# A change to a kernel

A Trainium2 kernel in raw Bass. Each change is traced through the code before it is run; then its result is given, and at the end why.

## The inputs

From the reference program:

~~~python
kernel_name = 'mk_adaln_d1_jaxref_r8_c30d81'
~~~

The reference program's inputs, by name, type and shape:

~~~text
L0_attn_hidden_states: float32 [16, 256, 256]
L0_attn_q_w: float32 [2048, 256]
L0_attn_q_b: float32 [2048]
L0_attn_k_w: float32 [2048, 256]
L0_attn_k_b: float32 [2048]
L0_attn_v_w: float32 [2048, 256]
L0_attn_v_b: float32 [2048]
L0_attn_a_w: float32 [16, 256]
L0_attn_a_b: float32 [16]
L0_attn_b_w: float32 [16, 256]
L0_attn_b_b: float32 [16]
L0_attn_og_w: float32 [2048, 256]
L0_attn_o_w: float32 [256, 2048]
L0_attn_o_b: float32 [256]
L0_ffn_gate_w: float32 [16, 256]
L0_ffn_w13: float32 [16, 352, 256]
L0_ffn_w2: float32 [16, 256, 176]
L0_ffn_sw13: float32 [704, 256]
L0_ffn_sw2: float32 [256, 352]
L0_c: float32 [16, 256]
L0_wmod: float32 [256, 1536]
~~~

## The kernel

This version passes the check below. Parts that the changes do not touch are left out, as marked.

~~~python
import concourse.bass as bass
from concourse import mybir
from contextlib import ExitStack
FP32 = mybir.dt.float32
F32R = mybir.dt.float32r
ALU = mybir.AluOpType
ACT = mybir.ActivationFunctionType
AX = mybir.AxisListType
P = 128
H = 256
KC = H // P
B = 16
# ... lines 13 to 19 left out
NH = 16
HG = 4
NG = NH // HG
CH = 64
E = 16
TOPK = 6
I = 176
IS = 2 * I
ER = P // E
ME = I // ER
# ... lines 30 to 43 left out
def heads(ap):
    return ap.rearrange("p (h d) -> p h d", d=P)
def one(ap, i, width=1):
    return ap[bass.ds(i, width)]
def prepare_weights(nc, q_w, k_w, v_w, og_w, o_w, w13, w2, sw13, sw2, ident, head_scr, tile_scr):
    ctx = ExitStack()
    with ctx:
        sb = lambda name, shape, dt=FP32: ctx.enter_context(nc.sbuf_tensor(name, shape, dt))
        sem = lambda name: ctx.enter_context(nc.semaphore(name))
        nat = [sb(f"w_nat{b}", [P, 5, H]) for b in range(2)]
        stage = [sb(f"w_stage{b}", [P, 2, HW_], F32R) for b in range(2)]
        bank = [[ctx.enter_context(nc.psum_tensor(f"w_bank{b}_{j}", [P, 512], FP32)) for j in range(3)]
# ... lines 56 to 67 left out
        block = ctx.enter_context(nc.Block())
        @block.sync
        def _(sp):
# ... lines 71 to 93 left out
            def load_tile(m, b):
                for j in range(2):
                    sp.dma_start(nat[b][:, j, :],
                                 w13[:, bass.ds(m * ER + j * I, ER), :]).then_inc(loaded[b], 16)
# ... lines 98 to 123 left out
        def _(pool):
            pool.memset(sw2_nat[:, :, IS:], 0.0).then_inc(padded, 1)
            pool.wait_ge(w2_loaded, 48)
            def copy_cols(m, b):
                after(pool, turned, NH + m - 1)
                pool.tensor_copy(w2_cols[b][:, :, :].rearrange("p c (e r) -> p c e r", e=E),
                                 w2_nat[:, :, :, bass.ds(m * ER, ER)]).then_inc(cols_copied, 1)
# ... lines 131 to 139 left out
        def _(pe):
            def turn_head(r, use, b):
# ... lines 142 to 144 left out
                for j in range(5):
                    for c in range(KC):
                        at = j * H + c * P
                        mm = pe.transpose(bank[b][at // 512][:, at % 512:at % 512 + P],
                                          nat[b][:, j, c * P:(c + 1) * P], ident)
                mm.then_inc(turned, 1)
            def turn_tile(m, loads, b):
# ... lines 152 to 165 left out
                for c in range(KC):
                    mm = pe.transpose(bank[b][1][:, c * P:(c + 1) * P], cols[c], ident)
                mm.then_inc(turned, 1)
# ... lines 169 to 213 left out
def modulation(nc, c, wmod, o_b, b_w, gate_w, b_b, ident, k):
    ctx = ExitStack()
    with ctx:
        sb = lambda name, shape: ctx.enter_context(nc.sbuf_tensor(name, shape, FP32))
        pb = lambda name: ctx.enter_context(nc.psum_tensor(name, [P, 512], FP32))
        sem = lambda name: ctx.enter_context(nc.semaphore(name))
# ... lines 220 to 223 left out
        turned_ps, mod_ps = pb("m_turned_ps"), pb("m_mod_ps")
# ... lines 225 to 227 left out
        block = ctx.enter_context(nc.Block())
# ... lines 229 to 243 left out
        def _(pe):
            pe.wait_ge(c_ready, 1)
            for j in range(3):
                for h in range(KC):
                    src = silu_c[:, h * P:(h + 1) * P] if j == 0 else narrow[:, j, h * P:(h + 1) * P]
                    at = (j * KC + h) * B
                    mm = pe.transpose(turned_ps[:, at:at + B], src, ident[0:B, 0:B])
            mm.then_inc(t_ready, 1)
            pe.wait_ge(t_copied, 1)
            for w in range(6 * KC):
                for h in range(KC):
                    mm = pe.matmul(parts[:, w, :], wmod_sb[:, h, w * P:(w + 1) * P], silu_t[:, h, :],
                                   start=(h == 0), stop=(h == KC - 1))
            mm.then_inc(mod_ready, 1)
        @block.vector
        def _(dve):
# ... lines 260 to 272 left out
            for w in (GA, GB):
                m, s = k.mod[:, w * KC:(w + 1) * KC, :], k.sign[:, :, :]
                dve.wait_ge(gained, steps)
                dve.tensor_scalar(s, m, 0.0, 2.0, ALU.is_ge, ALU.mult).then_inc(gained, 1)
                dve.wait_ge(gained, steps + 1)
                dve.scalar_tensor_tensor(out=m, in0=m, scalar=-1.0, in1=m, op0=ALU.mult, op1=ALU.max)\
# ... lines 279 to 282 left out
                dve.scalar_tensor_tensor(out=m, in0=s, scalar=-1.0, in1=m, op0=ALU.add, op1=ALU.mult)\
# ... lines 284 to 286 left out
            for h in range(KC):
                dve.tensor_scalar(k.ga_ob[:, h, :], k.mod[:, GA * KC + h, :], k.o_b[:, h:h + 1], None, ALU.mult)\
                   .then_inc(gained, 1)
            dve.wait_ge(gained, steps + KC)
def normalize_inputs(nc, x, ident, k, h_scr):
    ctx = ExitStack()
    with ctx:
        sb = lambda name, shape, dt=FP32: ctx.enter_context(nc.sbuf_tensor(name, shape, dt))
        sem = lambda name: ctx.enter_context(nc.semaphore(name))
# ... lines 296 to 305 left out
        turned_ps = [[ctx.enter_context(nc.psum_tensor(f"n_turned{b}_{c}", [P, 512], FP32)) for c in range(KC)]
                     for b in range(2)]
        beta_ps = [ctx.enter_context(nc.psum_tensor(f"n_beta{b}", [P, 512], FP32)) for b in range(2)]
# ... lines 309 to 315 left out
        block = ctx.enter_context(nc.Block())
# ... lines 317 to 339 left out
        def _(dve):
# ... lines 341 to 346 left out
            def normalize(s, b):
                dve.wait_ge(rstd_done, s + 1)
                after(dve, turned, s - 1)
                for t in range(TS):
                    i = dve.tensor_scalar(xn[b][:, t, :], x_in[b][:, t, :], mean_var[b][:, t, 0:1],
                                          rstd[b][:, t:t + 1], ALU.subtract, ALU.mult)
# ... lines 353 to 360 left out
            def finish(s, b):
# ... lines 362 to 368 left out
                dve.tensor_tensor(z, beta_ps[b][:, 0:TS * NH].rearrange("p (t h) -> p t h", h=NH),
                                  k.b_b[:, :].unsqueeze(1).broadcast_to([P, TS, NH]), ALU.add).then_inc(z_done, 1)
# ... lines 371 to 390 left out
            dve.scalar_tensor_tensor(out=soft[0][:, :], in0=z_all[:, :], scalar=-1.0, in1=z_all[:, :],
                                     op0=ALU.mult, op1=ALU.min).then_inc(softened, 1)
# ... lines 393 to 397 left out
            dve.wait_ge(softened, 5)
            dve.reciprocal(soft[0][:, :], soft[0][:, :]).then_inc(softened, 1)
            dve.wait_ge(softened, 6)
            dve.tensor_tensor(soft[1][:, :], soft[1][:, :], soft[0][:, :], ALU.mult).then_inc(softened, 1)
            dve.wait_ge(softened, 7)
            dve.tensor_tensor(soft[2][:, :], soft[2][:, :], soft[1][:, :], ALU.subtract).then_inc(softened, 1)
            dve.wait_ge(softened, 8)
            dve.scalar_tensor_tensor(out=k.beta[:, :, :].rearrange("p t h -> p (t h)"), in0=z_all[:, :], scalar=0.0,
                                     in1=soft[2][:, :], op0=ALU.max, op1=ALU.add).then_inc(softened, 1)
            dve.wait_ge(softened, 9)
        @block.gpsimd
        def _(pool):
            def root(s, b):
                pool.wait_ge(eps_added, s + 1)
                after(pool, xn_done, s - 1)
                pool.tensor_tensor(rstd[b][:, :], var_eps[b][:, :], k.minus_half[:, 0:TS], ALU.pow)\
                    .then_inc(rstd_done, 1)
            root(0, 0)
            root(1, 1)
            with pool.Fori(1, NS // 2) as j:
                for b in range(2):
                    root(2 * j + b, b)
        @block.tensor
        def _(pe):
            def turn(s, b):
                pe.wait_ge(xn_done, s + 1)
                after(pe, modulated, s - 1)
                for c in range(KC):
                    for t in range(TS):
                        mm = pe.transpose(turned_ps[b][c][:, t * P:(t + 1) * P], xn[b][:, t, c * P:(c + 1) * P], ident)
                mm.then_inc(turned, 1)
            def project(s, b):
                pe.wait_ge(modulated, s + 1)
                after(pe, z_done, s - 1)
                for t in range(TS):
                    for c in range(KC):
                        mm = pe.matmul(beta_ps[b][:, t * NH:(t + 1) * NH], h_f[b][:, c, t, :], k.b_wt[:, c, :],
                                       start=(c == 0), stop=(c == KC - 1))
                mm.then_inc(beta_done, 1)
            def both(s, b):
                turn(s, b)
                project(s, b)
            both(0, 0)
            both(1, 1)
            with pe.Fori(1, NS // 2) as j:
                for b in range(2):
                    both(2 * j + b, b)
        @block.scalar
        def _(act):
            def modulate(s, use, b):
                act.wait_ge(turned, s + 1)
                after(act, lo_done, s - 1)
                after(act, beta_done, s - 1)
                for c in range(KC):
                    for j in range(BS):
                        n = TS // BS
                        at = s * BS + j
                        i = act.activation(h_f[b][:, c, j * n:(j + 1) * n, :].rearrange("p t n -> p (t n)"),
                                           turned_ps[b][c][:, j * L:(j + 1) * L], ACT.Identity,
                                           bias=k.mod[:, SA * KC + c, bass.ds(at, 1)],
                                           scale=k.mod[:, CA * KC + c, bass.ds(at, 1)])
                i.then_inc(modulated, 1)
                act.wait_ge(modulated, s + 1)
                after(act, stored[b], 16 * use)
                for c in range(KC):
                    i = act.activation(stage[b][:, :, 0, c, :], h_f[b][:, c, :, :], ACT.Copy)
                i.then_inc(hi_done, 1)
            modulate(0, 0, 0)
            modulate(1, 0, 1)
            with act.Fori(1, NS // 2) as j:
                for b in range(2):
                    modulate(2 * j + b, j, b)
            act.wait_ge(softened, 1)
            act.activation(soft[1][:, :], soft[0][:, :], ACT.Exp).then_inc(softened, 1)
            act.wait_ge(softened, 3)
            act.activation(soft[2][:, :], soft[0][:, :], ACT.Ln).then_inc(softened, 1)
def attention(nc, q_b, k_b, v_b, ident, k, head_scr, h_scr, acc):
    ctx = ExitStack()
    with ctx:
        sb = lambda name, shape, dt=FP32: ctx.enter_context(nc.sbuf_tensor(name, shape, dt))
# ... lines 478 to 483 stand in the diff
        h_t = sb("h_t", [P, TS, 2, KC, P], F32R)
        bias = sb("a_bias", [P, 3, NH * P])
        raw = [[sb(f"{n}_sb{b}", [P, HG * P]) for b in range(2)] for n in "qkv"]
        squares = sb("squares", [P, 2, HG * P])
        sumsq = [sb(f"sumsq{b}", [P, 2 * HG]) for b in range(2)]
        guarded = [sb(f"guarded{b}", [P, 2 * HG]) for b in range(2)]
# ... lines 490 to 502 stand in the diff
        h_loaded = [sem(f"h_loaded{t}") for t in range(TS)]
        projected = [sem(f"{n}_projected") for n in "qkv"]
        biased = [sem(f"{n}_biased") for n in "qkv"]
        gate_projected, gate_ready = sem("gate_projected"), sem("gate_ready")
        q_squared, k_squared, summed, guard_done, inverted = (sem("q_squared"), sem("k_squared"), sem("summed"),
                                                              sem("guard_done"), sem("inverted"))
        q_scaled, scale_done, v_scaled = sem("q_scaled"), sem("v_scale_done"), sem("v_scaled")
        q_turned, k_turned, qt_copied, kt_copied = sem("q_turned"), sem("k_turned"), sem("qt_copied"), sem("kt_copied")
        scored, masked, attended, gated_done = sem("scored"), sem("masked"), sem("attended"), sem("gated_done")
        hi_done, lo_done = sem("gated_hi_done"), sem("gated_lo_done")
        out_projected = [sem(f"out_projected{c}") for c in range(KC)]
        added = [sem(f"added{c}") for c in range(KC)]
        Q, K, V = range(3)
        ORDER = [(w, 0) for w in (Q, K, V)] + [("gate", h) for h in range(HG)] + \
                [(w, t) for t in range(1, TS) for w in (Q, K, V)]
        def bank_of(what, t):
            return proj_ps[ORDER.index((what, t)) % 2]
        def bank_free(eng, i, what, t):
            at = ORDER.index((what, t)) - 2
            before, u = ORDER[at]
            j = i if at >= 0 else i - 1
            if before == "gate":
                after(eng, gate_ready, HG * j + u + 1)
            else:
                after(eng, biased[before], TS * j + u + 1)
        def iterations(eng, run, last=True):
            run(0)
            with eng.Fori(1, N) as i:
                run(i)
        block = ctx.enter_context(nc.Block())
        @block.sync
        def _(sp):
            for j, src in enumerate((q_b, k_b, v_b)):
                sp.dma_start(bias[:, j, :], src.rearrange("(a n) -> a n", a=1).partition_broadcast(P)
                             .rearrange("p a n -> p (a n)")).then_inc(bias_loaded, 16)
            def load_h(n, t):
                sp.dma_start(f32(h_t[:, t, :, :, :]).rearrange("p s c n -> p (s c n)"),
                             h_scr[bass.ds(n, 1)].rearrange("t p n -> (t p) n")).then_inc(h_loaded[t], 16)
            def load_qkv(g):
                sp.dma_start(f32(w_qkv[:, g % 2, :, :, :]).rearrange("p h s n -> p (h s) n"),
                             head_scr[g * HG:(g + 1) * HG, :, :, 0:QKVW].rearrange("h s p n -> p (h s) n"))\
                  .then_inc(qkv_loaded, 16)
            def load_gate(g):
                sp.dma_start(f32(w_gate[:, :, :, :]).rearrange("p h s n -> p (h s) n"),
                             head_scr[g * HG:(g + 1) * HG, :, :, QKVW:QKVW + H].rearrange("h s p n -> p (h s) n"))\
                  .then_inc(gate_w_loaded, 16)
            def load_out(g):
                sp.dma_start(f32(w_out[:, :, :, :]).rearrange("p h s n -> p (h s) n"),
                             head_scr[g * HG:(g + 1) * HG, :, :, QKVW + H:HW_].rearrange("h s p n -> p (h s) n"))\
                  .then_inc(out_w_loaded, 16)
            def refill(i, s_next, t):
                if t == 0:
                    sp.wait_ge(gate_projected, HG * (i + 1))
                sp.wait_ge(projected[V], TS * i + t + 1)
                load_h(s_next * TS + t, t)
            load_qkv(0)
            for t in range(TS):
                load_h(t, t)
            load_gate(0)
            load_out(0)
            for g in range(NG):
                first = g * NS
                for t in range(TS):
                    refill(first, 1, t)
                if g > 0:
                    sp.wait_ge(out_projected[KC - 1], first)
                    load_out(g)
                if g + 1 < NG:
                    sp.wait_ge(qkv_loaded, 16 * (g + 1))
                    load_qkv(g + 1)
                with sp.Fori(1, NS - 1) as s:
                    for t in range(TS):
                        refill(first + s, s + 1, t)
                if g + 1 < NG:
                    last = first + NS - 1
                    for t in range(TS):
                        refill(last, 0, t)
                        if t == 0:
                            load_gate(g + 1)
        @block.tensor
        def _(pe):
            def split_product(out, pairs):
                n = 3 * len(pairs)
                for j, ((w_hi, w_lo), (x_hi, x_lo)) in enumerate(pairs):
                    for m, (w, y) in enumerate(((w_hi, x_hi), (w_lo, x_hi), (w_hi, x_lo))):
                        mm = pe.matmul(out, w, y, start=(j == 0 and m == 0), stop=(3 * j + m == n - 1))
                return mm
            def project(i, t, what):
                g = i // NS
                if what == Q:
                    pe.wait_ge(h_loaded[t], 16 * (i + 1))
                    if t == 0:
                        pe.wait_ge(qkv_loaded, 16 * (g + 1))
                bank_free(pe, i, what, t)
                w = w_qkv[:, bass.ds(g % 2, 1), :, :, :].rearrange("p a h s n -> p (a h) s n")
                pairs = [([h_t[:, t, s, c, :] for s in range(2)],
                          [w[:, :, s, what * H + c * P:what * H + (c + 1) * P] for s in range(2)]) for c in range(KC)]
                split_product(heads(bank_of(what, t)[:, :]), pairs).then_inc(projected[what], 1)
            def project_gate(i, h):
                if h == 0:
                    for t in range(1, TS):
                        pe.wait_ge(h_loaded[t], 16 * (i + 1))
                    pe.wait_ge(gate_w_loaded, 16 * (i // NS + 1))
                bank_free(pe, i, "gate", h)
                pairs = [([w_gate[:, h, s, c * P:(c + 1) * P] for s in range(2)],
                          [h_t[:, :, s, c, :] for s in range(2)]) for c in range(KC)]
                split_product(heads(bank_of("gate", h)[:, :]), pairs).then_inc(gate_projected, 1)
            def turn(n, b):
                pe.wait_ge(q_scaled, n)
                after(pe, qt_copied, n - 1)
                for h in range(HG):
                    mm = pe.transpose(qt_ps[:, h * P:(h + 1) * P], raw[Q][b][:, h * P:(h + 1) * P], ident)
                mm.then_inc(q_turned, 1)
                pe.wait_ge(biased[K], n)
                after(pe, kt_copied, n - 1)
                for h in range(HG):
                    mm = pe.transpose(kt_ps[:, h * P:(h + 1) * P], raw[K][b][:, h * P:(h + 1) * P], ident)
                mm.then_inc(k_turned, 1)
            def score(n):
                pe.wait_ge(qt_copied, n)
# ... lines 623 to 638 stand in the diff
                    pe.wait_ge(hi_done, TS * i)
                    pe.wait_ge(lo_done, TS * i)
                    pe.wait_ge(out_w_loaded, 16 * ((i - 1) // NS + 1))
                pe.wait_ge(added[c], i)
                b = (i - 1) % 2
                pairs = [([w_out[:, h, s, c * P:(c + 1) * P] for s in range(2)],
                          [x[:, bass.ds(b, 1), h, :].rearrange("p a n -> p (a n)") for x in (gated_hi, gated_lo)])
                         for h in range(HG)]
                split_product(out_ps[c][:, :], pairs).then_inc(out_projected[c], 1)
            def run(i):
                first = isinstance(i, int) and i == 0
                for t in range(TS):
                    n = TS * i + t
                    b = (t - 1) % 2
                    before = not (first and t == 0)
                    project(i, t, Q)
                    if before:
                        turn(n, b)
                    project(i, t, K)
                    if before:
                        score(n)
                    project(i, t, V)
                    if before:
                        attend(n, b)
                    if t == 0:
                        for h in range(HG):
                            project_gate(i, h)
                    if t in (1, 2) and not first:
                        project_out(i, t - 1)
            iterations(pe, run)
            turn(TS * N, 1)
            score(TS * N)
            attend(TS * N, 1)
            for c in range(KC):
                project_out(N, c)
        @block.vector
        def _(dve):
            def add_bias(i, t, what):
                n = TS * i + t
                dve.wait_ge(projected[what], n + 1)
                after(dve, (q_turned, k_turned, attended)[what], n - 1)
                dve.tensor_tensor(raw[what][t % 2][:, :], bank_of(what, t)[:, :],
                                  bias[:, what, bass.ds((i // NS) * ST, ST)], ALU.add).then_inc(biased[what], 1)
# ... lines 682 to 695 stand in the diff
                dve.wait_ge(k_squared, n + 1)
                after(dve, guard_done, n - 1)
                dve.tensor_reduce(sumsq[b][:, :], squares[:, :, :].rearrange("p a (h d) -> p (a h) d", d=P), AX.X,
                                  ALU.add).then_inc(summed, 1)
                dve.wait_ge(summed, n + 1)
                after(dve, inverted, n - 1)
                dve.tensor_scalar(guarded[b][:, :], sumsq[b][:, :], NORM_EPS2, None, ALU.max).then_inc(guard_done, 1)
            def lo_part(n, i, t, b):
                dve.wait_ge(hi_done, n)
                at = [bass.ds(i % 2, 1), slice(None), slice(t * P, (t + 1) * P)]
                hi, lo = (x[:, at[0], at[1], at[2]].rearrange("p a h n -> p (a h) n") for x in (gated_hi, gated_lo))
                if t == 0:
                    after(dve, added[KC - 1], i)
                dve.tensor_tensor(lo, gated[b][:, :, :], f32(hi), ALU.subtract).then_inc(lo_done, 1)
            def add_out(i, c):
                dve.wait_ge(out_projected[c], i)
                dve.wait_ge(added[c], i)
                sums = acc[:, c, bass.ds(((i - 1) % NS) * ST, ST)]
                dve.tensor_tensor(sums, out_ps[c][:, :], sums, ALU.add).then_inc(added[c], 1)
            def run(i):
                first = isinstance(i, int) and i == 0
                for t in range(TS):
                    n = TS * i + t
                    tp, ip = (t - 1) % TS, i if t > 0 else i - 1
                    before = not (first and t == 0)
                    add_bias(i, t, Q)
                    add_bias(i, t, K)
                    if before:
                        mask(n)
                    sum_squares(n, t % 2)
                    add_bias(i, t, V)
                    if before:
                        apply_gate(n, tp, tp % 2)
                    if before:
                        lo_part(n, ip, tp, tp % 2)
                    if t in (2, 3) and not first:
                        add_out(i, t - 2)
            dve.wait_ge(bias_loaded, 48)
            for c in range(KC):
                dve.memset(acc[:, c, :], 0.0).then_inc(added[c], 1)
            iterations(dve, run)
            n = TS * N
            mask(n)
            apply_gate(n, TS - 1, 1)
            lo_part(n, N - 1, TS - 1, 1)
            for c in range(KC):
                add_out(N, c)
        @block.scalar
        def _(act):
            def copy_turned(n):
                act.wait_ge(q_turned, n)
                after(act, scored, n - 1)
                act.activation(q_t[:, :], qt_ps[:, :], ACT.Copy).then_inc(qt_copied, 1)
                act.wait_ge(k_turned, n)
                act.activation(k_t[:, :], kt_ps[:, :], ACT.Copy).then_inc(kt_copied, 1)
            def square(n, what, b):
                act.wait_ge(biased[what], n + 1)
                after(act, summed, n)
                act.activation(squares[:, what, :], raw[what][b][:, :], ACT.Square)\
                   .then_inc((q_squared, k_squared)[what], 1)
            def hi_part(n, i, t, b):
                act.wait_ge(gated_done, n)
                if t == 0:
                    after(act, added[KC - 1], i)
                act.activation(gated_hi[:, bass.ds(i % 2, 1), :, t * P:(t + 1) * P].rearrange("p a h n -> p (a h) n"),
                               gated[b][:, :, :], ACT.Copy).then_inc(hi_done, 1)
            def silu_gate(i, h):
                act.wait_ge(gate_projected, HG * i + h + 1)
                after(act, gated_done, TS * i)
                act.activation(gate[:, h, :], bank_of("gate", h)[:, :], ACT.Silu).then_inc(gate_ready, 1)
            def run(i):
                first = isinstance(i, int) and i == 0
                for t in range(TS):
                    n = TS * i + t
                    tp, ip = (t - 1) % TS, i if t > 0 else i - 1
                    before = not (first and t == 0)
                    if before:
                        copy_turned(n)
                    square(n, Q, t % 2)
                    square(n, K, t % 2)
                    if before:
                        hi_part(n, ip, tp, tp % 2)
                    if t == 0:
                        for h in range(HG):
# ... lines 780 to 785 left out
        def _(pool):
            def run(i):
                for t in range(TS):
# ... lines 789 to 795 left out
                    q = heads(raw[Q][b][:, :])
                    pool.tensor_tensor(q, q, inv_norm[b][:, 0:HG].unsqueeze(2).broadcast_to([P, HG, P]), ALU.mult)\
                        .then_inc(q_scaled, 1)
                    after(pool, v_scaled, n - 1)
                    pool.tensor_tensor(v_scale[b][:, :], inv_norm[b][:, HG:2 * HG],
                                       k.beta[:, bass.ds(n % NT, 1), bass.ds((i // NS) * HG, HG)]
                                       .rearrange("p a h -> p (a h)"), ALU.mult).then_inc(scale_done, 1)
                    pool.wait_ge(scale_done, n + 1)
                    pool.wait_ge(biased[V], n + 1)
                    v = heads(raw[V][b][:, :])
                    pool.tensor_tensor(v, v, v_scale[b][:, :].unsqueeze(2).broadcast_to([P, HG, P]), ALU.mult)\
                        .then_inc(v_scaled, 1)
            iterations(pool, run)
def route_tokens(nc, x, ident, k, acc, x1, h_hi, h_lo, combine):
    ctx = ExitStack()
    with ctx:
        sb = lambda name, shape, dt=FP32: ctx.enter_context(nc.sbuf_tensor(name, shape, dt))
        pb = lambda name: ctx.enter_context(nc.psum_tensor(name, [P, 512], FP32))
        sem = lambda name: ctx.enter_context(nc.semaphore(name))
# ... lines 815 to 825 left out
        delta_ps = [pb(f"r_delta_ps{j}") for j in range(2)]
        turned_ps = [pb(f"r_turned_ps{c}") for c in range(KC)]
        logit_ps, weight_ps, spread_ps = pb("r_logit_ps"), pb("r_weight_ps"), pb("r_spread_ps")
# ... lines 829 to 837 left out
        block = ctx.enter_context(nc.Block())
# ... lines 839 to 887 left out
        def _(pe):
            def weigh(s):
                pe.wait_ge(soft, SOFT * (s + 1))
                after(pe, weights_copied, s)
                for t in range(TS):
                    mm = pe.transpose(weight_ps[0:E, t * P:(t + 1) * P], picked[:, t, :], ident)
                mm.then_inc(weights_turned, 1)
# ... lines 895 to 897 left out
            def run(s, use, b):
                pe.wait_ge(scaled, s + 1)
                after(pe, x1_done, s)
                for t in range(TS):
                    for c in range(KC):
                        at = (t % 2) * H + c * P
                        mm = pe.transpose(delta_ps[t // 2][:, at:at + P], delta[:, c, t * P:(t + 1) * P], ident)
                mm.then_inc(delta_turned, 1)
# ... lines 906 to 909 left out
                for c in range(KC):
                    for t in range(TS):
                        mm = pe.transpose(turned_ps[c][:, t * P:(t + 1) * P], xn[:, t, c * P:(c + 1) * P], ident)
                mm.then_inc(turned, 1)
                pe.wait_ge(modulated, s + 1)
                after(pe, shifted, s)
                for t in range(TS):
                    for c in range(KC):
                        mm = pe.matmul(logit_ps[:, t * E:(t + 1) * E], h_f[:, c, t * P:(t + 1) * P], k.gate_wt[:, c, :],
                                       start=(c == 0), stop=(c == KC - 1))
                mm.then_inc(logits_done, 1)
# ... lines 921 to 930 left out
        def _(dve):
            logits = logit_ps[:, 0:TS * E].rearrange("p (t e) -> p t e", e=E)
            def by_expert(v):
                return v[:, :].unsqueeze(2).broadcast_to([P, TS, E])
            def choose(s, x1_step, stats_step, aggr_step, eps_step):
# ... lines 936 to 950 left out
                dve.tensor_tensor(prob[:, :, :], prob[:, :, :], by_expert(total), ALU.mult).then_inc(soft, 1)
                other = prob[:, :, :].unsqueeze(2).broadcast_to([P, TS, E, E])
                own = prob[:, :, :].unsqueeze(3).broadcast_to([P, TS, E, E])
                tied_ef = tied[:, :, :, :].rearrange("p t e f -> p t (e f)")
                earlier = k.earlier[:, :, :].rearrange("p e f -> p (e f)").unsqueeze(1).broadcast_to([P, TS, E * E])
# ... lines 956 to 959 left out
                dve.tensor_tensor(tied_ef, tied_ef, earlier, ALU.mult).then_inc(soft, 1)
# ... lines 961 to 966 left out
                dve.scalar_tensor_tensor(out=picked[:, :, :], in0=rank[:, :, :], scalar=float(TOPK),
                                         in1=prob[:, :, :], op0=ALU.is_lt, op1=ALU.mult).then_inc(soft, 1)
# ... lines 969 to 975 left out
                dve.tensor_tensor(picked[:, :, :], picked[:, :, :], by_expert(total), ALU.mult).then_inc(soft, 1)
# ... lines 977 to 996 left out
            def normalize(s):
                dve.wait_ge(rstd_done, s + 1)
                after(dve, turned, s)
                for t in range(TS):
                    i = dve.tensor_scalar(xn[:, t, :], x1[:, bass.ds(s * TS + t, 1), :].rearrange("p a c -> p (a c)"),
                                          mean_var[:, t, 0:1], rstd[:, t:t + 1], ALU.subtract, ALU.mult)
# ... lines 1003 to 1020 left out
def experts(nc, ident, k, tile_scr, h_hi, h_lo, combine, acc, x1, out):
    ctx = ExitStack()
    with ctx:
        sb = lambda name, shape, dt=FP32: ctx.enter_context(nc.sbuf_tensor(name, shape, dt))
        pb = lambda name: ctx.enter_context(nc.psum_tensor(name, [P, 512], FP32))
        sem = lambda name: ctx.enter_context(nc.semaphore(name))
# ... lines 1027 to 1033 left out
        g_ps = [pb(f"f_g_ps{b}") for b in range(2)]
        u_ps = [pb(f"f_u_ps{b}") for b in range(2)]
        y_ps = [pb(f"f_y_ps{c}") for c in range(KC)]
# ... lines 1037 to 1063 left out
        block = ctx.enter_context(nc.Block())
# ... lines 1065 to 1092 left out
        def _(pe):
            def up(p, u, s, w0, b):
# ... lines 1095 to 1097 left out
                for what, ps, free, done in ((0, g_ps[b], silu_done[b], g_done[b]), (1, u_ps[b], hid_done[b], u_done[b])):
                    after(pe, free, u)
                    at = bass.ds(s * ST, ST)
                    for c in range(KC):
                        cols = slice(what * H + c * P, what * H + (c + 1) * P)
                        for m, (ws, x) in enumerate(((0, h_hi), (1, h_hi), (0, h_lo))):
                            mm = pe.matmul(ps[:, :], wb[:, ws, cols], x[:, c, at],
                                           start=(c == 0 and m == 0), stop=(c == KC - 1 and m == 2))
                    mm.then_inc(done, 1)
            def down(u, w0, b, alone=False):
                pe.wait_ge(hi_done[b], u + 1)
                wb = w[w0 + b]
                for c in range(KC):
                    if b == 0:
                        after(pe, added[c], u)
                    cols = slice(2 * H + c * P, 2 * H + (c + 1) * P)
                    for m, (ws, x) in enumerate(((0, hid_hi[b]), (1, hid_hi[b]), (0, hid_lo[b]))):
# ... lines 1115 to 1117 left out
                        mm = pe.matmul(y_ps[c][:, :], wb[:, ws, cols], x[:, :], start=(b == 0 and m == 0), stop=last)
                    if b == 1 or alone:
                        mm.then_inc(y_done[c], 1)
                if b == 0 and not alone:
                    mm.then_inc(y_part, 1)
# ... lines 1123 to 1145 left out
            def turn(s, b):
                pe.wait_ge(scaled, s + 1)
                after(pe, summed, s - 1)
                for t in range(TS):
                    for c in range(KC):
                        at = (t % 2) * H + c * P
                        mm = pe.transpose((g_ps, u_ps)[t // 2][b][:, at:at + P], delta[b][:, c, t * P:(t + 1) * P],
                                          ident)
                mm.then_inc(turned, 1)
# ... lines 1155 to 1206 left out
            scale(0, 0)
            scale(1, 1)
            with act.Fori(1, NS // 2) as j:
                for b in range(2):
                    scale(2 * j + b, b)
        @block.vector
        def _(dve):
            def tile(p, u, s, b):
                dve.wait_ge(silu_done[b], u + 1)
                if is_shared(p):
                    a = silu_g[b]
                else:
                    a = silu_g[b]
                    dve.tensor_tensor(a[:, :], a[:, :], combine[:, bass.ds(s * ST, ST)], ALU.mult)\
                       .then_inc(weighted[b], 1)
                    dve.wait_ge(weighted[b], u + 1)
                dve.wait_ge(u_done[b], u + 1)
                after(dve, hi_done[b], u)
                after(dve, lo_done[b], u)
                dve.tensor_tensor(hid[b][:, :], u_ps[b][:, :], a[:, :], ALU.mult).then_inc(hid_done[b], 1)
            def lo(p, u, b):
                dve.wait_ge(hi_done[b], u + 1)
                dve.tensor_tensor(hid_lo[b][:, :], hid[b][:, :], f32(hid_hi[b][:, :]), ALU.subtract)\
                   .then_inc(lo_done[b], 1)
            def add(p, u, s):
                for c in range(KC):
                    dve.wait_ge(y_done[c], u + 1)
                    sums = acc[:, c, bass.ds(s * ST, ST)]
                    if isinstance(p, int) and p == 0:
                        i = dve.tensor_copy(sums, y_ps[c][:, :])
                    else:
                        i = dve.tensor_tensor(sums, y_ps[c][:, :], sums, ALU.add)
                    i.then_inc(added[c], 1)
            def run(p, w0, w_before):
                def unit(s, p_last, s_last):
                    u = NS * p + s
                    tile(p, u, s, 0)
                    lo(p, u, 0)
                    if p_last is not None:
                        add(p_last, u - 1, s_last)
                    if not is_last(p):
                        tile(p, u, s, 1)
                        lo(p, u, 1)
                if isinstance(p, int) and p == 0:
                    unit(0, None, None)
                    before = 0
                else:
                    unit(0, 0 if isinstance(p, int) and p == 1 else p - 1, NS - 1)
                with dve.Fori(1, NS) as s:
                    unit(s, p, s - 1)
            pairs(dve, run)
            add(PAIRS - 1, U - 1, NS - 1)
            def finish(s, b):
                dve.wait_ge(turned, s + 1)
                for j in range(2):
                    i = dve.tensor_tensor(res[b][:, 2 * j:2 * j + 2, :],
                                          (g_ps, u_ps)[j][b][:, :].rearrange("p (t c) -> p t c", t=2),
                                          x1[:, bass.ds(s * TS + 2 * j, 2), :], ALU.add)
                i.then_inc(summed, 1)
            finish(0, 0)
            finish(1, 1)
            with dve.Fori(1, NS // 2) as j:
                for b in range(2):
                    dve.wait_ge(stored[b], 16 * j)
                    finish(2 * j + b, b)
class Kept:
    pass
def build(nc, x, q_w, q_b, k_w, k_b, v_w, v_b, b_w, b_b, og_w, o_w, o_b, gate_w, w13, w2, sw13, sw2, c, wmod, out):
    ctx = ExitStack()
    with ctx:
        sb = lambda name, shape, dt=FP32: ctx.enter_context(nc.sbuf_tensor(name, shape, dt))
        dram = lambda name, shape: nc.dram_tensor(name, shape, FP32, kind="Internal").ap()
        ident = sb("ident", [P, P])
        k = Kept()
        k.mod = sb("mod", [P, 6 * KC, B])
        k.sign = sb("sign", [P, KC, B])
        k.ga_ob = sb("ga_ob", [P, KC, B])
        k.o_b = sb("o_b_sb", [P, KC])
        k.b_b = sb("b_b_sb", [P, NH])
        k.b_wt = sb("b_wt", [P, KC, NH])
# ... lines 1287 to 1293 stand in the diff
        tile_scr = dram("tile_scr", (NM, P, 2, MW))
        h_scr = dram("h_scr", (NT, P, 2 * KC * P))
        made = ctx.enter_context(nc.semaphore("constants_made"))
        with nc.Block() as block:
            @block.gpsimd
            def _(pool):
                pool.memset(ident[:, :], 0.0)
                pool.memset(k.minus_half[:, :], -0.5)
                pool.memset(k.causal[:, :], 1.0)
                pool.memset(k.earlier[:, :, :], 1.0)
                pool.memset(k.spread[:, :], 1.0).then_inc(made, 1)
# ... lines 1305 to 1320 stand in the diff
        normalize_inputs(nc, x, ident[:, :], k, h_scr)
        acc = sb("acc", [P, KC, T])
        attention(nc, q_b, k_b, v_b, ident[:, :], k, head_scr, h_scr, acc)
        x1 = sb("x1", [P, NT, H])
        h_hi, h_lo = sb("h_hi", [P, KC, T], F32R), sb("h_lo", [P, KC, T], F32R)
        combine = sb("combine", [P, T])
        route_tokens(nc, x, ident[:, :], k, acc, x1, h_hi, h_lo, combine)
        experts(nc, ident[:, :], k, tile_scr, h_hi, h_lo, combine, acc, x1, out)
_INS = ['L0_attn_hidden_states', 'L0_attn_q_w', 'L0_attn_q_b', 'L0_attn_k_w', 'L0_attn_k_b', 'L0_attn_v_w',
        'L0_attn_v_b', 'L0_attn_b_w', 'L0_attn_b_b', 'L0_attn_og_w', 'L0_attn_o_w', 'L0_attn_o_b',
        'L0_ffn_gate_w', 'L0_ffn_w13', 'L0_ffn_w2', 'L0_ffn_sw13', 'L0_ffn_sw2', 'L0_c', 'L0_wmod']
def kernel(**inputs):
    import numpy as _np
    import concourse.bacc as _bacc
    from concourse import mybir as _mybir
    from concourse.bass_utils import run_bass_kernel_spmd as _run
    nc = _bacc.Bacc("TRN2", target_bir_lowering=False, num_devices=1)
    arrays, args = {}, []
    for name in _INS:
        a = _np.ascontiguousarray(inputs[name])
        arrays[f"in_{name}_dram"] = a
        args.append(nc.dram_tensor(f"in_{name}_dram", a.shape, _mybir.dt.from_np(a.dtype), kind="ExternalInput").ap())
    out = nc.dram_tensor("out_dram", (B, L, H), _mybir.dt.float32, kind="ExternalOutput").ap()
    build(nc, *args, out)
    r = _run(nc, [arrays], core_ids=[0])
    return r.results[0]["out_dram"]
~~~

## The check

Each version is built for the chip and then run in the instruction-level simulator with its race detector on. The run must end, and the outputs must be finite and agree with the reference within bounds. A version can fail by a data race, a semaphore race, a deadlock, NaN or inf, wrong values, a read of memory that it has not written, or a refusal by the build. The simulator fills memory that was never written with NaN and refuses most reads of bytes that still belong to an earlier tile. The race detector takes semaphore waits and drains, with what follows from them, as order. Queue order serves between TensorE's matmuls and transposes, except in the row-tile case below; on another engine it does not order a compute instruction's write after an earlier compute instruction's read, whatever the distance. It also counts as data races, when nothing orders them, two engines on one PSUM bank and 32-partition quadrant, reads included; two matmuls from different row tiles of one tiling mode into one bank and quadrant; and two Pool instructions in which different Q7 cores both read or both write the same 16 partitions, the cores being counted from each operand's start partition. A wait on an engine's compute instruction covers its earlier compute instructions. Most reads of SBUF or PSUM bytes last written under another tensor's name are refused, padding included.

## Change 1, to the kernel above

~~~diff
--- before.py
+++ after.py
@@ -478,6 +478,7 @@
         pb = lambda name: ctx.enter_context(nc.psum_tensor(name, [P, 512], FP32))
         sem = lambda name: ctx.enter_context(nc.semaphore(name))
         N = NG * NS
+        NC = P // CH
         w_qkv = sb("w_qkv", [P, 2, HG, 2, QKVW], F32R)
         w_gate = sb("w_gate", [P, HG, 2, H], F32R)
         w_out = sb("w_out", [P, HG, 2, H], F32R)
@@ -490,13 +491,16 @@
         inv_norm = [sb(f"inv_norm{b}", [P, 2 * HG]) for b in range(2)]
         v_scale = [sb(f"v_scale{b}", [P, HG]) for b in range(2)]
         q_t, k_t = sb("q_t", [P, HG * P]), sb("k_t", [P, HG * P])
-        scores = sb("scores", [P, HG * P])
+        scores = sb("scores", [P, HG * CH])
         gate = sb("gate", [P, HG, ST])
         gated = [sb(f"gated{b}", [P, HG, P]) for b in range(2)]
         gated_hi = sb("gated_hi", [P, 2, HG, ST], F32R)
         gated_lo = sb("gated_lo", [P, 2, HG, ST], F32R)
         proj_ps = [pb("proj_ps0"), pb("proj_ps1")]
-        qt_ps, kt_ps, s_ps, av_ps = pb("qt_ps"), pb("kt_ps"), pb("s_ps"), pb("av_ps")
+        qt_ps, kt_ps = pb("qt_ps"), pb("kt_ps")
+        sav_ps = ctx.enter_context(nc.psum_tensor("sav_ps", [P, NC * 512], FP32))
+        s_ps = sav_ps[:, 0:HG * CH]
+        av_ps = [sav_ps[:, c * 512 + HG * CH:(c + 1) * 512] for c in range(NC)]
         out_ps = [pb(f"out_ps{c}") for c in range(KC)]
         qkv_loaded, gate_w_loaded, out_w_loaded, bias_loaded = (sem("qkv_loaded"), sem("gate_w_loaded"),
                                                                 sem("out_w_loaded"), sem("bias_loaded"))
@@ -623,16 +627,20 @@
                 pe.wait_ge(kt_copied, n)
                 after(pe, masked, n - 1)
                 for h in range(HG):
-                    at = slice(h * P, (h + 1) * P)
-                    mm = pe.matmul(s_ps[:, at], k_t[:, at], q_t[:, at], start=True, stop=True)
+                    for c in range(NC):
+                        at = slice(h * P + c * CH, h * P + (c + 1) * CH)
+                        mm = pe.matmul(s_ps[c * CH:(c + 1) * CH, h * CH:(h + 1) * CH], k_t[:, at], q_t[:, at],
+                                       start=True, stop=True)
                 mm.then_inc(scored, 1)
             def attend(n, b):
                 pe.wait_ge(masked, n)
                 pe.wait_ge(v_scaled, n)
                 after(pe, gated_done, n - 1)
                 for h in range(HG):
-                    at = slice(h * P, (h + 1) * P)
-                    mm = pe.matmul(av_ps[:, at], raw[V][b][:, at], scores[:, at], start=True, stop=True)
+                    for c in range(NC):
+                        rows, at = slice(c * CH, (c + 1) * CH), slice(h * CH, (h + 1) * CH)
+                        mm = pe.matmul(av_ps[c][:, at], raw[V][b][rows, h * P:(h + 1) * P], scores[rows, at],
+                                       start=True, stop=True)
                 mm.then_inc(attended, 1)
             def project_out(i, c):
                 if c == 0:
@@ -682,14 +690,18 @@
             def mask(n):
                 dve.wait_ge(scored, n)
                 after(dve, attended, n - 1)
-                dve.tensor_tensor(heads(scores[:, :]), heads(s_ps[:, :]),
-                                  k.causal[:, :].unsqueeze(1).broadcast_to([P, HG, P]), ALU.mult).then_inc(masked, 1)
+                by_head = lambda ap: ap.rearrange("p (h i) -> p h i", i=CH)
+                dve.tensor_tensor(by_head(scores[:, :]), by_head(s_ps),
+                                  k.causal[:, :].unsqueeze(1).broadcast_to([P, HG, CH]), ALU.mult).then_inc(masked, 1)
             def apply_gate(n, t, b):
                 dve.wait_ge(attended, n)
                 dve.wait_ge(gate_ready, HG * ((n - 1) // TS + 1))
                 after(dve, hi_done, n - 2)
                 after(dve, lo_done, n - 2)
-                dve.tensor_tensor(gated[b][:, :, :], heads(av_ps[:, :]), gate[:, :, t * P:(t + 1) * P], ALU.mult)\
+                av = sav_ps[:, :].rearrange("p (c n) -> p c n", c=NC)[:, :, HG * CH:]
+                dve.tensor_tensor(gated[b][:, :, :].rearrange("p h (c i) -> p c h i", c=NC),
+                                  av.rearrange("p c (h i) -> p c h i", i=CH),
+                                  gate[:, :, t * P:(t + 1) * P].rearrange("p h (c i) -> p c h i", c=NC), ALU.mult)\
                    .then_inc(gated_done, 1)
             def sum_squares(n, b):
                 dve.wait_ge(q_squared, n + 1)
@@ -1287,7 +1299,7 @@
         k.gate_wt = sb("gate_wt", [P, KC, E])
         k.beta = sb("beta", [P, NT, NH])
         k.minus_half = sb("minus_half", [P, 2 * HG])
-        k.causal = sb("causal", [P, P])
+        k.causal = sb("causal", [P, CH])
         k.earlier = sb("earlier", [P, E, E])
         k.spread = sb("spread", [E, P])
         head_scr = dram("head_scr", (NH, 2, P, HW_))
@@ -1305,16 +1317,17 @@
                 pool.wait_ge(made, 1)
                 pool.affine_select(out=ident[:, :], in_=ident[:, :], compare_op=ALU.not_equal, fill=1.0, base=0,
                                    pattern=[[-1, P]], channel_multiplier=1)
-                pool.affine_select(out=k.causal[:, :], in_=k.causal[:, :], compare_op=ALU.is_ge, fill=0.0, base=0,
-                                   pattern=[[1, P]], channel_multiplier=-1)
+                for c in range(P // CH):
+                    half = k.causal[c * CH:(c + 1) * CH, :]
+                    pool.affine_select(out=half, in_=half, compare_op=ALU.is_ge, fill=0.0, base=0,
+                                       pattern=[[1, CH]], channel_multiplier=-1)
                 pool.affine_select(out=k.earlier[:, :, :], in_=k.earlier[:, :, :], compare_op=ALU.is_ge, fill=0.0,
                                    base=-1, pattern=[[1, E], [-1, E]], channel_multiplier=0)
                 pool.affine_select(out=k.spread[:, :], in_=k.spread[:, :], compare_op=ALU.is_ge, fill=0.0, base=0,
                                    pattern=[[1, P]], channel_multiplier=-ER).then_inc(made, 1)
                 pool.wait_ge(made, 2)
                 pool.affine_select(out=k.spread[:, :], in_=k.spread[:, :], compare_op=ALU.is_ge, fill=0.0,
-                                   base=ER - 1, pattern=[[-1, P]], channel_multiplier=ER)
-                pool.memset(k.causal[0:CH, CH:P], 0.0).then_inc(made, 1)
+                                   base=ER - 1, pattern=[[-1, P]], channel_multiplier=ER).then_inc(made, 1)
                 pool.wait_ge(made, 3)
         prepare_weights(nc, q_w, k_w, v_w, og_w, o_w, w13, w2, sw13, sw2, ident[:, :], head_scr, tile_scr)
         modulation(nc, c, wmod, o_b, b_w, gate_w, b_b, ident[:, :], k)
~~~

### Trace

1. Hunks in order.
- `NC = P // CH` = 2.
- `scores` shrinks to [128, 256]. `s_ps` and `av_ps` become views of one `sav_ps` [128, 1024] fp32, two banks: `s_ps` is columns 0:256, `av_ps[0]` 256:512, `av_ps[1]` 768:1024.
- `score`: eight matmuls with 64 stationary columns, output partitions `c*CH`. `attend`: eight matmuls contracting over 64 rows from partition `c*CH`.
- `mask`: reads `s_ps` with a [128, 64] causal tile. `apply_gate`: reads both av views through 4-D patterns.
- `k.causal` becomes [128, 64].
- Setup: two half-partition `affine_select`s; the causal memset goes and its `made` increment moves to the last spread select.

2. Space. PSUM banks before: proj 2, qt, kt, s, av, out 2, total 8. After: proj 2, qt, kt, `sav_ps` 2, out 2, total 8. SBUF shrinks. Call `sav_ps` columns 0:512 bank A and 512:1024 bank B. Bank A now holds `s_ps` and `av_ps[0]`, which were in separate banks before. Bank B holds only `av_ps[1]`.

3. Setup on Pool. The memset of `k.causal` precedes the memset carrying `.then_inc(made, 1)`, and `pool.wait_ge(made, 1)` precedes the selects. A wait on a compute instruction covers the engine's earlier compute instructions, so that read is ordered. `made` counts 1 (memset), 2 (first spread select), 3 (second spread select), and `wait_ge(made, 3)` is still met. The removed memset owned no wait.

4. The Q7 rule for the two causal selects, which have no wait between them. With cores counted from the operand's start partition, the c=0 select uses cores 0-3 on partitions 0-63 and the c=1 select uses cores 0-3 on partitions 64-127. Between these two the partitions are disjoint. The neighbours `ident` and `k.earlier` start at partition 0, so cores 4-7 cover partitions 64-127 there, in other tensors. The wording of the check, "the same 16 partitions", does not state whether different tensors count. If they count, this is a data race in setup. The question is carried to the last step.

5. Causal values. For c=0 the kept elements are those with i − p ≥ 0, the old upper-left block. For c=1 the same triangle results if the channel index counts from the operand's start partition; with an absolute index, i − p < 0 everywhere and the half is all zero. The Trainium skill does not say which. The risk here is wrong values, seen only at the end of a run.

6. `score` operands. For h=0, c=1: `at` = 64:128, stationary `k_t[:, 64:128]` [128, 64], moving `q_t[:, 64:128]`, output `s_ps[64:128, 0:64]`. For h=3, c=1: `at` = 448:512, output columns 192:256. Both chunks are one row tile and two column tiles on disjoint quadrants. The Trainium skill, "PSUM — Partial Sum Buffer", allows different column tiles in one bank. Every matmul has `start=True, stop=True`, so cleared written-bits spoil no sum. All 128 × 256 elements are written before `mask` passes `wait_ge(scored, n)`.

7. `attend` operands. For c=0 both operands start at partition 0 and write bank A, columns 256 + h·64. For c=1 both start at partition 64 and write bank B, columns 768 + h·64. The two row tiles write different banks, which closes the row-tile rule inside `attend`. Output is [128 d, 64 queries], and `apply_gate` maps `p c h i` onto `gated` column c·64 + i, matching the gate slice. It has one PSUM input, as `mask` does. The dropped off-diagonal blocks were zero in the old mask: one by memset, the other because i − p < 0.

8. Which accesses touch bank A? TensorE writes in `score(n)` and `attend(n)`; VectorE reads in `mask(n)` and `apply_gate(n)`. Each pair of different engines needs an order.
- `attend(n)` against `mask(n)`: `pe.wait_ge(masked, n)`. Closed.
- `attend(n)` against `apply_gate(n-1)`: `after(pe, gated_done, n - 1)`. Closed.
- `mask(n)` against `attend(n-1)`: `after(dve, attended, n - 1)`. Closed.
- `apply_gate(n)` against `score(n)`: `attended` ≥ n comes later in TensorE order. Closed.
- `score(n)` against `apply_gate(n-1)`: new. `score` writes columns 0:256 on all four quadrants while `apply_gate` reads 256:512 of the same bank. `score` waits on `qt_copied`, `kt_copied` and `masked` ≥ n−1, with no wait on `gated_done`.

9. Does an indirect chain order that last pair? The loops contain `t in (2, 3)`, `HG * P` = 512 and `ST`-wide banks, consistent with TS = 4. Each semaphore counts one per call, so `gated_done` ≥ m means `apply_gate(m)` finished. VectorE order in step n: `add_bias(Q)`, `add_bias(K)`, `mask(n)`, `sum_squares(n)`, `add_bias(V)`, `apply_gate(n)`, `lo_part(n)`. `score(n)` waits on:
- `qt_copied` ≥ n, from `turn(n)`, from `q_scaled` ≥ n. That is the n-th Pool scaling, for 0-based tile n−1, which reaches back at most to the `sum_squares(n-1)` call in VectorE step n−1. The Pool waits before it (lines 789 to 795) are left out. That call precedes `apply_gate(n-1)`.
- `biased[K]` ≥ n, from `add_bias` K of step n−1, also earlier.
- `masked` ≥ n−1, earlier again.

10. TensorE's own earlier waits in step n, through `bank_free`. ORDER is Q0, K0, V0, four gates, Q1, K1, V1, Q2, and so on. For n=2 (i=0, t=2): `project(Q)` has index 10, `at` = 8, K1, so `biased[K]` ≥ 2, from step 1. `project(K)` has index 11, `at` = 9, V1, so `biased[V]` ≥ 2, the `add_bias(V)` of step 1. That instruction stands just before `apply_gate(1)` and does not cover it. `project(V)`, which waits on `biased[Q]` ≥ 3 and would cover it, comes after `score(2)`. `attend(1)` waits only for `gated_done` ≥ 0. So `score(2)` and `apply_gate(1)` are unordered on bank A.

11. Other trips. n=1 has no earlier `apply_gate`. For n=3: V2 gives `biased[V]` ≥ 3, again just short of `apply_gate(2)`. For n=4 (t=0): `at` = −2 and −1 give K3 and V3 of the previous iteration, the same gap. For n=5 (t=1): the waits are `gate_ready` ≥ 7 and 8, and `silu_gate` has `after(act, gated_done, TS * i)` = 4, so `score(5)` follows `apply_gate(4)`; that trip is closed. `project_out` waits `lo_done` ≥ TS·i only at t=1, after `score`. The final `score(TS * N)` follows `attend(TS*N − 1)`, which waits for `gated_done` ≥ TS·N − 2, so it is open too.

12. Is it a fault at disjoint columns? The check counts two engines on one bank and quadrant as a data race, reads included. The Trainium skill, "PSUM — Partial Sum Buffer", states that a different address in the same bank and quadrant still collides. The missing order is structural and does not depend on timing.

13. Weighing. The unordered pair `score(2)` and `apply_gate(1)` on bank A holds on every schedule by the printed waits, early in attention. The open Q7 question of step 4 would come earlier and is the same kind of fault. The causal-index doubt would show only later. No printed line gives grounds for a build refusal, though the 4-D operands leave a small chance of one. The forecast is a data race, a PSUM bank conflict between TensorE and VectorE.

Verdict before the run: it fails with a data race (chance of passing: 4 in 100).

### Result

The version failed with a data race.

~~~text
RaceCondition: Serialization hazard (Pool instruction with Q7 core 4 reading SBUF partitions 64-79 then Pool instruction with Q7 core 0 reading SBUF partitions 64-79): the earlier instruction is Pool instruction #11 and engine Pool is only synchronized with Pool instructions through #9 when the current instruction issues; two Q7 cores both reading, or both writing, the same 16 SBUF partitions at the same time can corrupt data and hang the Pool engine (seen on trn2 hardware). Make the Pool engine wait for the earlier instruction's completion before it issues the current one.
Earlier instruction:
I-58 :  PL TensorScalarAffineSelect out=[dt.float32@ident_set:[[128, 128], [1, 128]]] in=[R[Pool_val_1065353216_59], dt.float32@ident_set:[[128, 128], [1, 128]]] base=0 pattern=[[-1, 128]] channel_multiplier=1 compare_op=AluOpType.not_equal fill_value=nan 
Current instruction:
I-62 :  PL TensorScalarAffineSelect out=[dt.float32@causal_set+4096:[[64, 64], [1, 64]]] in=[R[Pool_zero], dt.float32@causal_set+4096:[[64, 64], [1, 64]]] base=0 pattern=[[1, 64]] channel_multiplier=-1 compare_op=AluOpType.is_ge fill_value=nan 
~~~

## Trying a fix

Step 4 found it: the `ident` select's core 4 reads partitions 64-79, then the c=1 causal select's core 0 does, with only #9 synchronized. Every select should start at partition 0. The step 9-11 gap, `score(n)` against `apply_gate(n-1)`, also needs a wait.

~~~diff
--- before.py
+++ after.py
@@ -627,4 +627,5 @@
                 pe.wait_ge(kt_copied, n)
                 after(pe, masked, n - 1)
+                after(pe, gated_done, n - 1)
                 for h in range(HG):
                     for c in range(NC):
@@ -1318,8 +1319,6 @@
                 pool.affine_select(out=ident[:, :], in_=ident[:, :], compare_op=ALU.not_equal, fill=1.0, base=0,
                                    pattern=[[-1, P]], channel_multiplier=1)
-                for c in range(P // CH):
-                    half = k.causal[c * CH:(c + 1) * CH, :]
-                    pool.affine_select(out=half, in_=half, compare_op=ALU.is_ge, fill=0.0, base=0,
-                                       pattern=[[1, CH]], channel_multiplier=-1)
+                pool.affine_select(out=k.causal[0:CH, :], in_=k.causal[0:CH, :], compare_op=ALU.is_ge, fill=0.0,
+                                   base=0, pattern=[[1, CH]], channel_multiplier=-1)
                 pool.affine_select(out=k.earlier[:, :, :], in_=k.earlier[:, :, :], compare_op=ALU.is_ge, fill=0.0,
                                    base=-1, pattern=[[1, E], [-1, E]], channel_multiplier=0)
@@ -1327,4 +1326,6 @@
                                    pattern=[[1, P]], channel_multiplier=-ER).then_inc(made, 1)
                 pool.wait_ge(made, 2)
+                pool.affine_select(out=k.causal[:, :], in_=k.causal[:, :], compare_op=ALU.is_ge, fill=0.0,
+                                   base=CH, pattern=[[1, CH]], channel_multiplier=-1)
                 pool.affine_select(out=k.spread[:, :], in_=k.spread[:, :], compare_op=ALU.is_ge, fill=0.0,
                                    base=ER - 1, pattern=[[-1, P]], channel_multiplier=ER).then_inc(made, 1)
~~~

All setup selects now start at partition 0, so each core keeps its own partitions. With base 64, the full select keeps rows 0-63 and cuts the second triangle; `made` 2 orders it after the first, and `made` still reaches 3. `score(n)` now follows `apply_gate(n-1)`, which needs only TensorE work of earlier steps, so no deadlock is expected. The remaining risk is a left-out line or the 4-D operands. Chance of passing: 88 in 100.

The patched version passed the check.

The run confirms that the setup race is gone in the simulator; the patched version was not run on a chip. The Pool edits cure it and keep the change whole. "also needs a wait" is false: `qt_copied` ≥ n already implies `gated_done` ≥ n−1, so the line in `score` is redundant. "Every select should start at partition 0" is one remedy; completion waits around the c=1 select would also serve. No run tested either edit alone.

## Why change 1 failed

The check's rule decides the case: two Pool instructions may not have different Q7 cores both read or both write the same 16 partitions without a completion wait or an explicit drain between them, and cores count from each operand's start partition. The tensor does not matter. Before the change every operand of these selects started at partition 0, so each 16 partitions kept one core, and neighbouring selects needed no wait for this rule.

The PSUM pair is no second fault. `hi_part(n-1)` waits for `gated_done` ≥ n−1 before ScalarE reaches `copy_turned(n)`, which raises `qt_copied` to n. `score(n)` waits for that count, so it already follows `apply_gate(n-1)`.

This kernel was not run on a chip. The message says that such overlap can corrupt data and hang the Pool engine, and that this was seen on trn2 hardware.

The trace in hindsight. The trace forecast the right kind of outcome by a wrong cause. Step 4 named the partitions and the `ident` and `k.earlier` neighbours but left the pair open; different tensors do count.

The PSUM conflict is false. Step 9 missed ScalarE's order through `hi_part` and `copy_turned`.
- Step 10, "`score(2)` and `apply_gate(1)` are unordered": `qt_copied` ≥ 2 implies `gated_done` ≥ 1.
- Step 11, "the same gap": n=3 and n=4 imply `gated_done` ≥ 2 and 3. "Open too" is false as well: the printed loop runs `hi_part(TS*N - 1)` in its last step, before any copy in ScalarE's left-out tail can raise `qt_copied` to TS·N.
- Step 12, "missing order is structural", and step 13, "holds on every schedule": the order exists.

Step 5's doubt about the channel index is not settled by the runs shown. The patched version avoids it, since both causal selects start at partition 0, where the two ways of counting agree.

To carry over. When a change gives a Pool instruction an operand that starts at a partition other than 0, check for a completion wait before and after it against neighbouring Pool instructions on those partitions, whatever tensor they use. Before calling a PSUM pair unordered, follow each awaited semaphore back through the earlier waits of the engine that increments it.
